# A change to a kernel

A Trainium2 kernel in raw Bass. Each change is traced through the code before it is run; then its result is given, and at the end why.

## The inputs

The reference program's inputs, by name, type and shape:

~~~text
x: float32 [1, 256, 512]
ctx_2048: float32 [1, 4096, 512]
L0_xattn_wq: float32 [512, 2048]
L0_xattn_wk: float32 [512, 512]
L0_xattn_wv: float32 [512, 512]
L0_xattn_wo: float32 [2048, 512]
L0_xattn_wk_ctx: float32 [512, 512]
L0_xattn_wv_ctx: float32 [512, 512]
L0_xattn_q_norm_w: float32 [128]
L0_xattn_k_norm_w: float32 [128]
L0_attn_W_in: float32 [2320, 512]
L0_attn_conv_w: float32 [1280, 4]
L0_attn_conv_b: float32 [1280]
L0_attn_dt_bias: float32 [16]
L0_attn_A_log: float32 [16]
L0_attn_D: float32 [16]
L0_attn_norm_weight: float32 [1024]
L0_attn_W_out: float32 [512, 1024]
L0_ffn_gate_w: float32 [512, 32]
L0_ffn_wg: float32 [32, 512, 192]
L0_ffn_wu: float32 [32, 512, 192]
L0_ffn_wd: float32 [32, 192, 512]
L0_ffn_sg: float32 [512, 384]
L0_ffn_su: float32 [512, 384]
L0_ffn_sd: float32 [384, 512]
~~~

## The kernel

This version passes the check below. Parts that the changes do not touch are left out, as marked.

~~~python
import numpy as np
import concourse.bass as bass
from concourse import mybir
F32 = mybir.dt.float32
F32R = mybir.dt.float32r
ALU = mybir.AluOpType
ACT = mybir.ActivationFunctionType
AX = mybir.AxisListType.X
P = 128
L, DM = 256, 512
TT = L // P
KD = DM // P
# ... lines 13 to 16 left out
REP = NH // NKV
TK = TC + L
KTILES = TK // P
NPAIR = KTILES // 2
CH = 512
NCHK = TC // CH + 1
# ... lines 23 to 27 left out
PIECE = 1024
# ... lines 29 to 34 left out
NEXP = 4
EXP_STEP = 1024
# ... lines 37 to 40 left out
DI, NS, MH, MP = 1024, 128, 16, 64
DX = DI + 2 * NS
DCONV = 4
PAD = DCONV - 1
NCT = DX // P
PAIRS = (8, 0, 2, 4, 6)
NE, FE, TOPK, FS = 32, 192, 6, 384
# ... lines 48 to 59 left out
    def take(self, name, shape, dtype=F32, parts=P):
        n = 4 * int(np.prod(shape))
        n = (n + 31) // 32 * 32
        assert self.used + n <= self.size, (name, self.used, n, self.size)
        t = self.nc.alloc_sbuf_tensor_at(name, [parts, *shape], dtype, offset=self.base + self.used)
        self.used += n
        return t
# ... lines 67 to 72 left out
    def wait_ge(self, sem, value):
        if self.seen.get(sem.name, 0) < value:
            self.seen[sem.name] = value
            self.e.wait_ge(sem, value)
class Plan:
# ... lines 78 to 122 left out
    def add(self, h, qt, c, bank=None):
        bank = self.next_bank() if bank is None else bank
# ... lines 125 to 151 left out
def build_program(nc, t):
    from contextlib import ExitStack
    ctx = ExitStack()
    with ctx:
        def sem(name):
            return ctx.enter_context(nc.semaphore(name))
# ... lines 158 to 165 left out
        bank = [ctx.enter_context(nc.psum_tensor(f"bank{i}", [P, 512], F32)) for i in range(8)]
# ... lines 167 to 169 left out
        keep = region["keep"]
        x_sb = keep.take("x_sb", [TT, DM])
        ident = keep.take("ident", [P])
# ... lines 173 to 176 left out
        stats = keep.take("stats", [TT, 6])
        moments = keep.take("moments", [TT, 2])
# ... lines 179 to 187 left out
        gate_w = keep.take("gate_w", [KD, NE])
# ... lines 189 to 235 left out
        w_xb = sp_.take("w_xb", [KD, 2 * NS + MH])
# ... lines 237 to 240 left out
        w_z = w_in.take("w_z", [KD, DI])
        w_xa = w_in.take("w_xa", [KD, DI])
        x_pad = m23.take("x_pad", [NCT, PAD + L])
        xc = m23.take("xc", [NCT, L])
        gate = m23.take("gate", [TT, DI])
        mv = region["s01"].again()
        w_out = mv.take("w_out", [DI // P, DM])
        decays = [mv.take(f"decays{i}", [MH, P]) for i in range(2)]
        mp = region["pt"].again()
        xdt = [mp.take(f"xdt{i}", [MH, MP]) for i in range(2)]
        state = mp.take("state", [DI])
        y = Region(nc, region["q"].base + 24576, 8192).take("y", [TT, DI])
        xD = Region(nc, region["v"].base + 24576, 8192).take("xD", [TT, DI])
        xds = Region(nc, region["k"].base + 5 * 6144, 4096).take("xds", [DI])
        ms = Region(nc, region["v"].base + 32768, 2048)
# ... lines 256 to 261 stand in the diff
        b_nat = keep.take("b_nat", [NS])
        junk = Region(nc, m23.base, 4096).take("junk", [DI])
        yT = Region(nc, m23.base + 4096, 8192).take("yT", [DI // P, L])
        ysum = keep.take("ysum", [TT, 1])
        yrs = keep.take("yrs", [TT, 1])
# ... lines 267 to 270 left out
        e_hl = [reg.take(f"e_hl{i}", [2, 3, 512], F32R) for i, reg in enumerate([hq, hq, hs, hs, fs])]
        over_xc = Region(nc, m23.base + 14464, 10240)
        fn = over_xc.take("fn", [TT, DM])
        fT = over_xc.take("fT", [KD, L])
        over_gate = Region(nc, m23.base + 24704, 8192)
        fT_parts = over_gate.take("fT_parts", [2, KD, L], F32R)
        fT_hl = [fT_parts[:, 0], fT_parts[:, 1]]
        comb = region["s01"].again().take("comb", [NE, L])
# ... lines 279 to 285 left out
        scores_x = fs.take("scores_x", [TT, NE + 2])
        replaced = fs.take("replaced", [TT, NE + 2])
        top = fs.take("top", [TT, 8])
        cw = fs.take("cw", [TT, NE])
        csum = fs.take("csum", [TT, 1])
        crec = fs.take("crec", [TT, 1])
        cT = fs.take("cT", [L], parts=NE)
        consts = sem("consts")
        ln_stat, ln_rstd, ln_out, ln_turned = sem("ln_stat"), sem("ln_rstd"), sem("ln_out"), sem("ln_turned")
# ... lines 295 to 297 left out
        x_in, sides_in, w_raw_in = sem("in_x"), sem("in_sides"), sem("in_w_raw")
        k_out, v_out = [sem(f"out_k{i}") for i in range(2)], [sem(f"out_v{i}") for i in range(2)]
        self_out = sem("out_self")
        k_in, v_in = [sem(f"in_k{i}_then_comb") for i in range(NPIECE)], [sem(f"in_v{i}_then_comb") for i in range(NPIECE)]
        small_in, w_xb_in = sem("in_small"), sem("in_w_xb")
        w_xa_in, w_z_in, w_out_in = sem("in_w_xa"), sem("in_w_z"), sem("in_w_out")
        e_in, c_out = ctx_in + first_in, sem("out_c")
        comb_in, comb_total = (k_in + v_in)[:NE // 4], 16 * NKV
        ctx_total = [16 * (NBATCH // NCR)] * NCR + [16] * BT
        out_sent = sem("out_x")
        wc_hi, wc_lo, ctx_hi, ctx_lo, ctx_proj = sem("wc_hi"), sem("wc_lo"), sem("ctx_hi"), sem("ctx_lo"), sem("ctx_proj")
        ksq_done, kssq_done, krs_done, kn_done = sem("ksq"), sem("kssq"), sem("krs"), sem("kn")
        v_hi, v_lo, k_turned, ks_hi, ks_lo, k_tail = sem("v_hi"), sem("v_lo"), sem("k_turned"), sem("ks_hi"), sem("ks_lo"), sem("k_tail")
        w_hi, w_lo, xnT_hi, xnT_lo, rope_done = sem("w_hi"), sem("w_lo"), sem("xnT_hi"), sem("xnT_lo"), sem("rope_done")
        own_proj, own_sq, own_ssq, own_rs, own_nm, own_rot = (sem("own_" + n) for n in ("proj", "sq", "ssq", "rs", "nm", "rot"))
        own_turned, own_hi, own_lo, vself_hi, vself_lo = (sem("own_" + n) for n in ("turned", "hi", "lo", "vhi", "vlo"))
        scored, maxed, nmax, expd, pturned = sem("scored"), sem("maxed"), sem("nmax"), sem("expd"), sem("pturned")
        p_hi, p_lo, pv, inv, spread, rden_done = sem("p_hi"), sem("p_lo"), sem("pv"), sem("inv"), sem("spread"), sem("rden_done")
        ho_sum = sem("ho_sum")
        ho, oT_hi, oT_lo = sem("ho"), sem("oT_hi"), sem("oT_lo")
        wo_hi_done, wo_lo_d, wo_lo_p, wo_done, x1 = sem("wo_hi_done"), sem("wo_lo_dve"), sem("wo_lo_pool"), sem("wo_done"), sem("x1")
        uT_done, ea_done, pads_w_out, zp, gated_z = (sem(n) for n in ("uT_done", "ea_done", "pads_w_out", "zp", "gated_z"))
# ... lines 320 to 325 stand in the diff
        gate_copied, gate_sum, up_copied, up_sum = sem("gate_copied"), sem("gate_sum"), sem("up_copied"), sem("up_sum")
        e_hi, e_lo, upped, silu, weighted, prod, act_hi, act_lo, downed, last_down, o_done = (
            sem(n) for n in ("e_hi", "e_lo", "upped", "silu", "weighted", "prod", "act_hi", "act_lo", "downed", "last_down", "o_done"))
        def own_index(n):
            return n if n < TT else n - TT
# ... lines 331 to 344 left out
                port.wait_ge(rden_done, prev[1] + 1)
        H15 = NH - 1
        BANK_X = {(0, 0): 2, (0, 1): 5, (1, 0): 7, (1, 1): 4}
        BANK_DEC = {(0, 0): (1, 3), (0, 1): (4, 6), (1, 0): (5, 1), (1, 1): (7, 0)}
        BANK_Y = {(0, 0): 3, (0, 1): 6, (1, 0): 6, (1, 1): 7}
        GATE_UP = ((0, 1), (2, 3), (6, 7))
        NUM = {(0, 0): 0, (0, 1): 1, (1, 0): 2, (1, 1): 3}
        v_, ex_, den2_, s_, s2_, ac_, rl_, dt_, dA_ = (d[:, :, :] for d in dtb)
        def pe_program(e):
            pe = Port(e)
            def three(dst, lhs, rhs, first=True, last=True):
                for m, (a, w) in enumerate(PRODUCTS):
                    done = e.matmul(dst, lhs(a), rhs(w), start=first and m == 0, stop=last and m == 2)
                return done
            def turn_rows(n, tt, src):
                b = 6 + tt
                for k in range(KD):
                    done = e.transpose(bank[b][:, k * P:(k + 1) * P], src[:, tt, k * P:(k + 1) * P], ident[:, :])
                done.then_inc(ln_turned, 1)
            def project(i):
# ... lines 365 to 368 left out
                for k in range(KD):
                    for n, (a, w) in enumerate(PRODUCTS):
# ... lines 371 to 407 left out
            for i in range(NT):
# ... lines 409 to 416 left out
                n, half = step_of(i)
# ... lines 418 to 421 left out
            def score(s):
                h, qt, c, b = plan.chunks[s]
                g, lo = h // REP, c * CH
# ... lines 425 to 569 left out
            for tt in range(TT):
                b, span = 6 + tt, slice(tt * P, (tt + 1) * P)
# ... lines 572 to 575 left out
            e.transpose(bank[0][:, 0:P], xc[:, 8, 0:P], ident[:, :]).then_inc(gm_bt, 1)
            def x_rows(tt, c, bank_sem, bank_count):
                b, span = BANK_X[tt, c], slice(tt * P, (tt + 1) * P)
                pe.wait_ge(xc_done, 6 + 4 * c)
                pe.wait_ge(bank_sem, bank_count)
                for i in range(4):
                    done = e.transpose(bank[b][:, i * P:(i + 1) * P], xc[:, 4 * c + i, span], ident[:, :])
                done.then_inc(xt, 1)
            def decay_rows(tt, c, q, bank_sem, bank_count):
                b, h0 = BANK_DEC[tt, c][q], 8 * c + 4 * q
                pe.wait_ge(cs_done, 1)
                pe.wait_ge(bank_sem, bank_count)
                for i in range(4):
                    done = e.transpose(bank[b][:, i * P:(i + 1) * P], cs[:, tt, h0 + i:h0 + i + 1].to_broadcast([P, P]), ident[:, :])
                done.then_inc(drow, 1)
            def y_rows(tt, c, bank_sem, bank_count):
                b = BANK_Y[tt, c]
                pe.wait_ge(dmask, NUM[tt, c] + 1)
                pe.wait_ge(xr, 2 * NUM[tt, c] + 1)
                pe.wait_ge(bank_sem, bank_count)
                for i in range(8):
                    h = 8 * c + i
# ... lines 598 to 606 stand in the diff
            x_rows(1, 0, gq, 2)
# ... lines 608 to 614 stand in the diff
            decay_rows(1, 0, 1, dsub_d, 1)
            y_rows(0, 0, dsub_a, 1)
            x_rows(1, 1, dsub_d, 2)
# ... lines 618 to 629 stand in the diff
                pe.wait_ge(bank_sem, bank_count)
# ... lines 631 to 680 stand in the diff
                                 start=k == 0, stop=False)
                        done = e.matmul(bank[b][:, 0:L], w[:, 1, m, k * P:(k + 1) * P], fT_parts[:, 0, k, :], start=False, stop=k == KD - 1)
                    done.then_inc(upped, 1)
            def down(j):
# ... lines 685 to 691 stand in the diff
                    if j == NFT - 1:
                        done.then_inc(last_down, 1)
# ... lines 694 to 707 stand in the diff
            for j in range(NFT - DOWN_LAG, NFT):
                down(j)
# ... lines 710 to 718 stand in the diff
                e.tensor_scalar(write_to[:, tt, :], x_sb[:, tt, :], moments[:, tt, 0:1], rstd[:, tt, :], ALU.subtract, ALU.mult).then_inc(ln_out, 1)
            def rest_of_k(i):
                slot, s, tb = (i // BT) % 2, i % BT, 4 + i % 2
                dve.wait_ge(ks_hi, i + 1)
                hi_at, lo_at = (k_stage[slot][:, :, j, s * P:(s + 1) * P] for j in range(2))
                e.scalar_tensor_tensor(out=lo_at, in0=bank[tb][:, :].rearrange("p (g t) -> p g t", g=NKV), scalar=k_w[:, 0:1], in1=hi_at,
                                       op0=ALU.mult, op1=ALU.subtract).then_inc(ks_lo, 1)
            def after(i):
# ... lines 727 to 730 left out
                e.tensor_scalar(k_ssq[z][:, :], k_ssq[z][:, :], 1.0 / HD, 1e-6, ALU.mult, ALU.add).then_inc(kssq_done, 1)
                dve.wait_ge(v_hi, i + 1)
                e.tensor_tensor(v_stage[slot][:, :, 1, s, :], bank[2 + z][:, :].rearrange("p (g d) -> p g d", g=NKV), v_stage[slot][:, :, 0, s, :],
                                ALU.subtract).then_inc(v_lo, 1)
                dve.wait_ge(krs_done, i + 1)
                e.tensor_tensor(heads(k_normed[z][:, :]), heads(bank[z][:, :]), per_head(k_rs[z][:, :]), ALU.mult).then_inc(kn_done, 1)
# ... lines 737 to 741 left out
            def own_split(n):
# ... lines 743 to 746 left out
                src = bank[7][:, :].rearrange("p (h t) -> p h t", h=4)
                hi, lo = (k_self[0][:, :, to], k_self[1][:, :, to]) if c == 0 else (qT[j][:, 4 * (c - 2):4 * (c - 1), to] for j in range(2))
# ... lines 749 to 775 left out
            for i in range(NT):
# ... lines 777 to 790 left out
                n, half = step_of(i)
# ... lines 792 to 797 left out
            def evict(s):
                h, qt, c, b = plan.chunks[s]
                row, lo = 2 * (h % 2) + qt, c * CH
# ... lines 801 to 817 left out
            def maximum(h, qt):
                row, m = 2 * (h % 2) + qt, 2 * h + qt
# ... lines 820 to 879 left out
            bias = dt_bias[:, :].unsqueeze(1).to_broadcast([P, TT, MH])
# ... lines 881 to 886 left out
            def softplus_steps():
# ... lines 888 to 901 left out
                yield e.scalar_tensor_tensor(out=ac_, in0=ac_, scalar=1.0, in1=s_, op0=ALU.add, op1=ALU.mult).then_inc(dtc, 1)
                yield e.tensor_scalar(rl_, v_, 0.0, None, ALU.max).then_inc(dtc, 1)
                dve.wait_ge(dtc, 16)
                yield e.scalar_tensor_tensor(out=dt_, in0=ac_, scalar=2.0, in1=rl_, op0=ALU.mult, op1=ALU.add).then_inc(dtc, 1)
                dve.wait_ge(dtc, 17)
                dve.wait_ge(ea_done, 1)
                yield e.scalar_tensor_tensor(out=dA_, in0=dt_, scalar=-1.0, in1=ea2, op0=ALU.mult, op1=ALU.mult).then_inc(dtc, 1)
            softplus = softplus_steps()
            for n, lo in enumerate(PAIRS):
                dve.wait_ge(xpad_done, n + 1)
                dve.wait_ge(pads_w_out, 1)
                for j in range(DCONV):
                    for i in range(2):
                        ct, z = lo + i, 2 * (n % 2) + i
                        if j == 0:
                            if n >= 2:
                                dve.wait_ge(xc_done, 2 * (n - 2) + i + 1)
                            e.tensor_scalar(conv_acc[z][:, :], x_pad[:, ct, 0:L], conv_w[:, ct, 0:1], None, ALU.mult).then_inc(conv, 1)
                        else:
                            dve.wait_ge(conv, 8 * n + 2 * (j - 1) + i + 1)
                            e.scalar_tensor_tensor(out=conv_acc[z][:, :], in0=x_pad[:, ct, j:j + L], scalar=conv_w[:, ct, j:j + 1], in1=conv_acc[z][:, :],
# ... lines 923 to 932 stand in the diff
            def x_rows(tt, c):
                b, hh, cc = BANK_X[tt, c], slice(8 * c, 8 * c + 8), slice(c * 512, (c + 1) * 512)
                src = bank[b][:, :].rearrange("p (h d) -> p h d", h=8)
                dve.wait_ge(xt, NUM[tt, c] + 1)
                dve.wait_ge(dtc, 17)
                e.tensor_tensor(xdt[tt][:, hh, :], src, dtb[7][:, tt, hh].unsqueeze(2).to_broadcast([P, 8, MP]), ALU.mult).then_inc(xr, 1)
                dve.wait_ge(xp, 5)
                e.tensor_tensor(xD[:, tt, cc].rearrange("p (h d) -> p h d", h=8), src, d_all[:, hh].unsqueeze(2).to_broadcast([P, 8, MP]),
                                ALU.mult).then_inc(xr, 1)
            def decay_rows(tt, c):
# ... lines 943 to 951 stand in the diff
                dve.wait_ge(gq, tt + 1)
                e.tensor_tensor(decays[tt][:, hh, :], decays[tt][:, hh, :], g_m[tt][:, :].unsqueeze(1).to_broadcast([P, 8, P]), ALU.mult).then_inc(dmask, 1)
            def y_rows(tt, c):
                b, cc, n = BANK_Y[tt, c], slice(c * 512, (c + 1) * 512), NUM[tt, c]
                dve.wait_ge(ydiag, n + 1)
                if tt:
                    dve.wait_ge(xD1, c + 1)
                else:
                    dve.wait_ge(xr, 2 * n + 2)
                e.tensor_tensor(y[:, tt, cc], bank[b][:, :], xD[:, tt, cc], ALU.add).then_inc(yrow, 1)
# ... lines 962 to 990 stand in the diff
            decay_rows(1, 0)
            mask_rows(0, 1)
            y_rows(0, 0)
# ... lines 994 to 1014 stand in the diff
                e.tensor_tensor(dst[:, 1], src[:, :, :], dst[:, 0], ALU.subtract).then_inc(e_lo, 1)
            def tokens_turned(tt):
                src = bank[6 + tt][:, :].rearrange("p (k t) -> p k t", k=KD)
                sl = slice(tt * P, (tt + 1) * P)
                dve.wait_ge(fT_h, tt + 1)
                e.tensor_tensor(fT_hl[1][:, :, sl], src, fT_hl[0][:, :, sl], ALU.subtract).then_inc(fT_l, 1)
                e.tensor_copy(fT[:, :, sl], src).then_inc(fT_l, 1)
            dve.wait_ge(x2, 1)
            layernorm(4, 0, fn)
            rest_of_e(0)
# ... lines 1025 to 1033 stand in the diff
                e.max(top[:, tt, :], scores_x[:, tt, :]).then_inc(topk, 1)
            for tt in range(TT):
                dve.wait_ge(topk, 1 + tt)
                e.tensor_copy(top[:, tt, TOPK:8], scores_x[:, tt, NE:NE + 2]).then_inc(topk, 1)
            for tt in range(TT):
                dve.wait_ge(topk, 3 + tt)
                e.match_replace(replaced[:, tt, :], top[:, tt, :], scores_x[:, tt, :], -4.0).then_inc(topk, 1)
            for tt in range(TT):
                dve.wait_ge(topk, 5 + tt)
                e.tensor_scalar(replaced[:, tt, 0:NE], replaced[:, tt, 0:NE], -3.0, None, ALU.is_lt).then_inc(topk, 1)
            for tt in range(TT):
                dve.wait_ge(topk, 7 + tt)
                e.tensor_tensor(cw[:, tt, :], replaced[:, tt, 0:NE], scores_x[:, tt, 0:NE], ALU.mult).then_inc(topk, 1)
            for tt in range(TT):
                dve.wait_ge(topk, 9 + tt)
                e.reduce_sum(csum[:, tt, :], cw[:, tt, :], AX).then_inc(topk, 1)
            for tt in range(TT):
                dve.wait_ge(topk, 11 + tt)
                e.tensor_scalar(csum[:, tt, :], csum[:, tt, :], 1e-20, None, ALU.add).then_inc(topk, 1)
            for tt in range(TT):
                dve.wait_ge(topk, 13 + tt)
# ... lines 1055 to 1058 left out
            def sum_gate(j):
# ... lines 1060 to 1063 left out
                e.tensor_tensor(hid[z][0][:, :], gate_2[z][:, :], bank[GATE_UP[j % 3][0]][:, 0:L], ALU.add).then_inc(gate_sum, 1)
            def sum_up(j):
# ... lines 1066 to 1069 left out
                e.tensor_tensor(up_w[z][:, :], up_2[z][:, :], bank[GATE_UP[j % 3][1]][:, 0:L], ALU.add).then_inc(up_sum, 1)
            def gate_up(j):
# ... lines 1072 to 1075 left out
                    dve.wait_ge(silu, j + 1)
                dve.wait_ge(up_sum, j + 1)
                if j >= 2:
                    dve.wait_ge(act_lo, j - 1)
                e.tensor_tensor(hid[z][1][:, :], hid[z][0][:, :], up_w[z][:, :], ALU.mult).then_inc(prod, 1)
# ... lines 1081 to 1087 stand in the diff
                    rest_of_act(j - 1)
                sum_up(j)
# ... lines 1090 to 1096 stand in the diff
            for tt in range(TT):
                dve.wait_ge(last_down, tt + 1)
                e.tensor_tensor(fn[:, tt, :], x_sb[:, tt, :], bank[4 + tt][:, :], ALU.add).then_inc(o_done, 1)
        def act_program(e):
            act = Port(e)
            def split_ctx(i):
# ... lines 1103 to 1109 left out
                e.copy(ctx_hl[z][:, 0], ctx_raw[b % NCR][:, s]).then_inc(ctx_hi, 1)
            def main_of_k(i):
# ... lines 1112 to 1117 left out
                e.activation(k_stage[slot][:, :, 0, s * P:(s + 1) * P], bank[tb][:, :].rearrange("p (g t) -> p g t", g=NKV), ACT.Copy,
                             scale=k_w[:, 0:1]).then_inc(ks_hi, 1)
# ... lines 1120 to 1162 left out
            for i in range(NT):
# ... lines 1164 to 1174 left out
                n, half = step_of(i)
# ... lines 1176 to 1186 left out
            def exponential(p):
                h, qt, i = plan.parts[p]
                row, z = 2 * (h % 2) + qt, h % 2
                lo, hi = i * EXP_STEP, (i + 1) * EXP_STEP if i < NEXP - 1 else (NCHK - 1) * CH + keys_of(qt, NCHK - 1)
# ... lines 1191 to 1205 left out
            for h in range(NH):
                z = h % 2
                for kk in range(NPAIR):
# ... lines 1209 to 1224 left out
                    if kk == SPREAD_AT:
                        act.wait_ge(spread, h + 1)
                        e.copy(rden_all[z][:, :], bank[plan.spread_bank[h]][:, 0:L]).then_inc(rden_done, 1)
# ... lines 1228 to 1233 left out
            e.activation(ea[:, :], a_log[:, :], ACT.Exp).then_inc(ea_done, 1)
            for tt in range(TT):
                act.wait_ge(ln_turned, 3 + tt)
                e.copy(uT[:, :, tt * P:(tt + 1) * P], bank[6 + tt][:, :].rearrange("p (k t) -> p k t", k=KD)).then_inc(uT_done, 1)
            act.wait_ge(dtc, 2)
            e.activation(ex_, ac_, ACT.Exp, scale=-1.0).then_inc(dt_exp, 1)
            def gate_z(tt, c):
                act.wait_ge(zp, 2 * tt + c + 1)
# ... lines 1242 to 1250 stand in the diff
            gate_z(1, 0)
# ... lines 1252 to 1265 stand in the diff
                    done = e.activation(decays[tt][:, h0 + i, :], bank[b][:, i * P:(i + 1) * P], ACT.Relu, bias=cs[:, tt, h0 + i:h0 + i + 1], scale=-1.0)
                done.then_inc(dsub_a, 1)
                rows = decays[tt][:, h0:h0 + 4, :]
                act.wait_ge(dsub_a, d + 1)
                e.activation(rows, rows, ACT.Exp, scale=-1.0).then_inc(dec_e, 1)
            def scale_of_y(tt):
                act.wait_ge(yrow, 4 * tt + 4)
                act.wait_ge(zp, 4)
                act.wait_ge(xp, 5)
                e.activation(junk[:, :], y[:, tt, :], ACT.Square, accum_out=ysum[:, tt, :]).then_inc(ysq_done, 1)
            decay_rows(0, 0)
            decay_rows(0, 1)
            for c in range(2):
                act.wait_ge(st_yo, c + 1)
                e.copy(state[:, c * 512:(c + 1) * 512], bank[(0, 2)[c]][:, :]).then_inc(bnat_st, 1)
            decay_rows(1, 0)
            decay_rows(1, 1)
            scale_of_y(0)
            scale_of_y(1)
            def main_of_e(j):
                act.wait_ge(e_in[j % NRAW], ctx_total[j % NRAW] + 16 * (j // NRAW + 1))
                if j >= NHL:
                    act.wait_ge(downed, j - NHL + 1)
                e.copy(e_hl[j % NHL][:, 0], e_raw[j % NRAW][:, :, :]).then_inc(e_hi, 1)
            def tokens_turned(tt):
                sl = slice(tt * P, (tt + 1) * P)
                act.wait_ge(ln_turned, 5 + tt)
# ... lines 1293 to 1304 stand in the diff
                    act.wait_ge(gate_sum, j - 1)
                e.copy(gate_2[j % 2][:, :], bank[GATE_UP[j % 3][0]][:, L:2 * L]).then_inc(gate_copied, 1)
            def copy_up(j):
                act.wait_ge(upped, 2 * j + 2)
                if j >= 2:
                    act.wait_ge(up_sum, j - 1)
                e.copy(up_2[j % 2][:, :], bank[GATE_UP[j % 3][1]][:, L:2 * L]).then_inc(up_copied, 1)
# ... lines 1312 to 1314 left out
            def main_of_act(j):
# ... lines 1316 to 1318 left out
                e.copy(act_hl[j % 3][0][:, :], hid[j % 2][1][:, :]).then_inc(act_hi, 1)
# ... lines 1320 to 1328 left out
        def pool_program(e):
# ... lines 1330 to 1358 left out
            for i in range(NT):
# ... lines 1360 to 1369 left out
                n, half = step_of(i)
# ... lines 1371 to 1374 left out
            def finish_head(h):
                pool.wait_ge(oT_hi, h + 1)
                e.tensor_tensor(outT[1][:, h, :], head_out[h % 2][:, :], outT[0][:, h, :], ALU.subtract).then_inc(oT_lo, 1)
            def rest_of_wo(i):
                if i % 2:
                    pool.wait_ge(wo_hi_done, i + 1)
                    e.tensor_tensor(wo_lo[:, i, :], wo_sb[:, i, :], wo_hi[:, i, :], ALU.subtract).then_inc(wo_lo_p, 1)
# ... lines 1382 to 1390 left out
            for tt in range(TT):
                inverse_std(2 + tt, tt)
            e.memset(x_pad[:, :, 0:PAD], 0.0).then_inc(pads_w_out, 1)
            pool.wait_ge(w_out_in, 16)
            pool.wait_ge(small_in, 112)
# ... lines 1396 to 1410 stand in the diff
                ex0, ex1 = expert_parts(j)
                half = hid[j % 2][0]
                pool.wait_ge(silu, j + 1)
                pool.wait_ge(comb_in[ex0 // 4], comb_total + 16)
                pool.wait_ge(comb_in[ex1 // 4], comb_total + 16)
                if ex0 == ex1:
                    done = e.tensor_tensor(half[:, :], half[:, :], comb[:, ex0, :], ALU.mult)
                else:
                    for p0, ex in ((0, ex0), (H2, ex1)):
                        done = e.tensor_tensor(half[p0:p0 + H2, :], half[p0:p0 + H2, :], comb[p0:p0 + H2, ex, :], ALU.mult)
                done.then_inc(weighted, 1)
        def sp_program(e):
# ... lines 1423 to 1449 left out
            def load_k(g, i, lo=None, hi=None):
                lo, hi = lo or i * PIECE, hi or min((i + 1) * PIECE, TK)
                e.dma_start(kT[:, :, lo:hi].bitcast(F32), k_spill[g][:, :, lo:hi].rearrange("l p t -> p l t")).then_inc(k_in[i], 16)
            def load_v(g, i):
                lo, hi = i * PIECE // P, min((i + 1) * PIECE, TK) // P
# ... lines 1455 to 1475 left out
            for i in range(NT):
# ... lines 1477 to 1482 left out
                n, half = step_of(i)
# ... lines 1484 to 1500 left out
            for h in range(NH):
                for kk in range(NPAIR):
# ... lines 1503 to 1511 left out
                    if n >= 0:
                        h0, k0 = divmod(n, NPAIR)
# ... lines 1514 to 1592 left out
    a["w_out"] = tiles(i["L0_attn_W_out"].T)
# ... lines 1594 to 1597 left out
    a["gate_w"] = tiles(i["L0_ffn_gate_w"])
# ... lines 1599 to 1623 left out
~~~

## The check

Each version is built for the chip and then run in the instruction-level simulator with its race detector on. The run must end, and the outputs must be finite and agree with the reference within bounds. A version can fail by a data race, a semaphore race, a deadlock, NaN or inf, wrong values, a read of memory that it has not written, or a refusal by the build. The simulator fills memory that was never written with NaN and refuses most reads of bytes that still belong to an earlier tile. The race detector takes semaphore waits and drains, with what follows from them, as order. Queue order serves between TensorE's matmuls and transposes, except in the row-tile case below; on another engine it does not order a compute instruction's write after an earlier compute instruction's read, whatever the distance. It also counts as data races, when nothing orders them, two engines on one PSUM bank and 32-partition quadrant, reads included; two matmuls from different row tiles of one tiling mode into one bank and quadrant; and two Pool instructions in which different Q7 cores both read or both write the same 16 partitions, the cores being counted from each operand's start partition. A wait on an engine's compute instruction covers its earlier compute instructions. Most reads of SBUF or PSUM bytes last written under another tensor's name are refused, padding included.

## Change 1, to the kernel above

~~~diff
--- before.py
+++ after.py
@@ -256,6 +256,7 @@
         conv_acc = [(ms if i < 2 else mv).take(f"conv_acc{i}", [L]) for i in range(4)]
         dtb = [keep.take(f"dt{i}", [TT, MH]) for i in range(9)]
         cs = keep.take("cs", [TT, MH])
+        ncs = keep.take("ncs", [TT, MH])
         ecs = keep.take("ecs", [MH])
         dec0 = keep.take("dec0", [MH])
         g_m = [keep.take(f"g_m{i}", [P]) for i in range(2)]
@@ -320,6 +321,7 @@
         dt_mm, dtc, dt_exp, xp, xpad_done, conv, xc_done = (sem(n) for n in ("dt_mm", "dtc", "dt_exp", "xp", "xpad_done", "conv", "xc_done"))
         cs_done, gm_bt, gq, bnat_st, xt, xr = (sem(n) for n in ("cs_done", "gm_bt", "gq", "bnat_st", "xt", "xr"))
         dec_exp, drow, dsub_d, dsub_a, dec_e, dmask = (sem(n) for n in ("dec_exp", "drow", "dsub_dve", "dsub_act", "dec_e", "dmask"))
+        xds_state = sem("xds_state")
         xds_off, st_yo, ydiag, yrow, xD1 = (sem(n) for n in ("xds_off", "st_yo", "ydiag", "yrow", "xD1"))
         y_turned, yT_done, ysq_done, ys2, yrs_done, yp, x2 = (sem(n) for n in ("y_turned", "yT_done", "ysq_done", "ys2", "yrs_done", "yp", "x2"))
         fT_h, fT_l, rl_ct, sg_done, sent, topk = (sem(n) for n in ("fT_h", "fT_l", "rl_ct", "sg_done", "sent", "topk"))
@@ -598,9 +600,9 @@
                     done = e.matmul(bank[b][:, i * MP:(i + 1) * MP], decays[tt][:, h, :], xdt[tt][:, h, :], start=True, stop=True)
                 done.then_inc(ydiag, 1)
             x_rows(0, 0, xpad_done, 3)
+            decay_rows(0, 0, 0, xpad_done, 5)
             project_z(1, 1)
-            x_rows(0, 1, cs_done, 2)
-            decay_rows(0, 0, 0, xpad_done, 5)
+            x_rows(0, 1, cs_done, 3)
             decay_rows(0, 0, 1, gated_z, 3)
             decay_rows(0, 1, 0, gated_z, 4)
             decay_rows(0, 1, 1, gq, 1)
@@ -608,7 +610,7 @@
             for c in range(2):
                 b = (0, 2)[c]
                 pe.wait_ge(bnat_st, 1)
-                pe.wait_ge(xds_off, c + 1)
+                pe.wait_ge(xds_state, c + 1)
                 pe.wait_ge(xr, 2)
                 e.matmul(bank[b][:, :], b_nat[:, :], xds[:, c * 512:(c + 1) * 512], start=True, stop=True).then_inc(st_yo, 1)
             decay_rows(1, 0, 0, xr, 4)
@@ -618,12 +620,6 @@
             y_rows(0, 1, dsub_a, 2)
             decay_rows(1, 1, 0, xr, 6)
             decay_rows(1, 1, 1, bnat_st, 2)
-            for c in range(2):
-                b = (2, 5)[c]
-                pe.wait_ge(bnat_st, 3)
-                if c:
-                    pe.wait_ge(dsub_d, 3)
-                e.matmul(bank[b][:, :], xc[:, 9, P:2 * P], state[:, c * 512:(c + 1) * 512], start=True, stop=True).then_inc(st_yo, 1)
             def turn_y(tt, c, bank_sem, bank_count):
                 b = ((1, 3), (0, 2))[tt][c]
                 pe.wait_ge(yrow, 2 * NUM[tt, c] + 2)
@@ -631,50 +627,72 @@
                 for i in range(4):
                     done = e.transpose(bank[b][:, i * P:(i + 1) * P], y[:, tt, (4 * c + i) * P:(4 * c + i + 1) * P], ident[:, :])
                 done.then_inc(y_turned, 1)
-            def project_y(tt, half):
-                b = 4 + tt
+            turn_y(0, 0, dsub_a, 3)
+            for c in range(2):
+                b = (2, 5)[c]
+                pe.wait_ge(bnat_st, 3)
+                if c:
+                    pe.wait_ge(dsub_d, 3)
+                e.matmul(bank[b][:, :], xc[:, 9, P:2 * P], state[:, c * 512:(c + 1) * 512], start=True, stop=True).then_inc(st_yo, 1)
+            def project_y(tt, half, turn_between=None):
+                b, last = 4 + tt, half == 1 and tt == TT - 1
                 pe.wait_ge(yT_done, 2 * tt + half + 1)
-                for k in range(4 * half, 4 * half + 4):
-                    done = e.matmul(bank[b][:, :], yT[:, k, tt * P:(tt + 1) * P], w_out[:, k, :], start=k == 0, stop=k == DI // P - 1)
-                if half:
-                    done.then_inc(yp, 1)
+                for lo, n in ((0, 256), (256, 256)) if last else ((0, 512),):
+                    for k in range(4 * half, 4 * half + 4):
+                        if turn_between and k == 4 * half + 2:
+                            turn_between()
+                        done = e.matmul(bank[b][:, lo:lo + n], yT[:, k, tt * P:(tt + 1) * P], w_out[:, k, lo:lo + n],
+                                        start=k == 0, stop=k == DI // P - 1 and lo + n == 512)
+                    if half:
+                        done.then_inc(yp, 1)
             def route_logits(tt):
                 pe.wait_ge(fT_l, 2 * tt + 2)
                 pe.wait_ge(small_in, 112)
-                pe.wait_ge(yT_done, 2)
+                pe.wait_ge(x2, 1)
                 for k in range(KD):
-                    done = e.matmul(bank[3][:, tt * NE:(tt + 1) * NE], fT[:, k, tt * P:(tt + 1) * P], gate_w[:, k, :], start=k == 0, stop=k == KD - 1)
+                    done = e.matmul(bank[4][:, tt * NE:(tt + 1) * NE], fT[:, k, tt * P:(tt + 1) * P], gate_w[:, k, :], start=k == 0, stop=k == KD - 1)
                 done.then_inc(rl_ct, 1)
-            turn_y(0, 0, dsub_a, 3)
             turn_y(0, 1, yrow, 1)
             pe.wait_ge(pads_w_out, 9)
             pe.wait_ge(xr, 8)
             project_y(0, 0)
             y_rows(1, 0, yrow, 4)
             y_rows(1, 1, dsub_d, 4)
-            project_y(0, 1)
-            turn_y(1, 0, dsub_a, 4)
-            turn_y(1, 1, xds_off, 3)
-            pe.wait_ge(xds_off, 4)
+            project_y(0, 1, turn_between=lambda: turn_y(1, 0, dsub_a, 4))
+            turn_y(1, 1, xds_off, 1)
+            pe.wait_ge(xds_off, 2)
             project_y(1, 0)
             pe.wait_ge(ln_out, 5)
             pe.wait_ge(yrow, 6)
             turn_rows(4, 0, fn)
             project_y(1, 1)
             route_logits(0)
+            def up_half(tt):
+                w = e_hl[0]
+                pe.wait_ge(e_lo, 1)
+                pe.wait_ge(yT_done, 4)
+                pe.wait_ge(fT_h, tt + 1)
+                for m, b in enumerate(GATE_UP[0]):
+                    for k in range(KD):
+                        e.matmul(bank[b][:, tt * P:(tt + 1) * P], w[:, 1, m, k * P:(k + 1) * P], fT_parts[:, 0, k, tt * P:(tt + 1) * P],
+                                 start=k == 0, stop=False)
+                pe.wait_ge(fT_l, 2 * tt + 1)
+                for m, b in enumerate(GATE_UP[0]):
+                    for k in range(KD):
+                        done = e.matmul(bank[b][:, :].rearrange("p (x t) -> p x t", x=2)[:, :, tt * P:(tt + 1) * P], w[:, 0, m, k * P:(k + 1) * P],
+                                        fT_parts[:, :, k, tt * P:(tt + 1) * P], start=False, stop=k == KD - 1)
+                    if tt:
+                        done.then_inc(upped, 1)
+            up_half(0)
             pe.wait_ge(ln_out, 6)
             pe.wait_ge(yrow, 8)
             turn_rows(5, 1, fn)
+            up_half(1)
             def up(j):
                 w = e_hl[j % NHL]
                 pe.wait_ge(e_lo, j + 1)
-                pe.wait_ge(fT_l, 3)
                 if j >= 3:
                     pe.wait_ge(prod, j - 2)
-                else:
-                    pe.wait_ge(yT_done, 4)
-                    if j == 1:
-                        pe.wait_ge(sg_done, 1)
                 for m, b in enumerate(GATE_UP[j % 3]):
                     for k in range(KD):
                         e.matmul(bank[b][:, :].rearrange("p (x t) -> p x t", x=2), w[:, 0, m, k * P:(k + 1) * P], fT_parts[:, :, k, :],
@@ -685,7 +703,7 @@
                 w = e_hl[j % NHL]
                 pe.wait_ge(act_lo, j + 1)
                 if j == 0:
-                    pe.wait_ge(x2, 2)
+                    pe.wait_ge(x2, 3)
                     pe.wait_ge(topk, 19)
                 for tt in range(TT):
                     done = three(bank[4 + tt][:, :], lambda a: act_hl[j % 3][a][:, tt * P:(tt + 1) * P], lambda d: w[:, d, 2, :], j == 0, j == NFT - 1)
@@ -694,14 +712,15 @@
                 if j < NFT - 1:
                     done.then_inc(downed, 1)
             for j in range(NFT):
-                up(j)
-                if j == 0:
+                if j:
+                    up(j)
+                else:
                     route_logits(1)
                 if j == 1:
                     pe.wait_ge(topk, 18)
-                    pe.wait_ge(x2, 2)
+                    pe.wait_ge(x2, 3)
                     for tt in range(TT):
-                        done = e.transpose(bank[4][0:NE, tt * P:(tt + 1) * P], cw[:, tt, :], ident[:, :])
+                        done = e.transpose(bank[5][0:NE, tt * P:(tt + 1) * P], cw[:, tt, :], ident[:, :])
                     done.then_inc(rl_ct, 1)
                 if j >= DOWN_LAG:
                     down(j - DOWN_LAG)
@@ -710,9 +729,10 @@
         def dve_program(e):
             dve = Port(e)
             def layernorm(n, tt, write_to):
-                e.bn_stats(stats[:, tt, :], x_sb[:, tt, :]).then_inc(ln_stat, 1)
+                if n < 5:
+                    e.bn_stats(stats[:, tt, :], x_sb[:, tt, :]).then_inc(ln_stat, 1)
                 dve.wait_ge(ln_stat, 3 * n + 1)
-                e.bn_aggr(moments[:, tt, :], stats[:, tt, :]).then_inc(ln_stat, 1)
+                e.bn_aggr(moments[:, tt, :], stats[:, tt, :] if n < 5 else stats[:, :, :]).then_inc(ln_stat, 1)
                 dve.wait_ge(ln_stat, 3 * n + 2)
                 e.tensor_scalar(shifted[:, tt, :], moments[:, tt, 1:2], 1e-5, None, ALU.add).then_inc(ln_stat, 1)
                 dve.wait_ge(ln_rstd, n + 1)
@@ -923,10 +943,12 @@
                                                    op0=ALU.mult, op1=ALU.add).then_inc(conv, 1)
                     for _ in range((1, 1, 2, 0, 0)[n]):
                         next(softplus)
-            dve.wait_ge(dt_mm, 2)
-            e.tensor_copy(cs[:, :, :].rearrange("p t h -> p (t h)"), bank[5][:, 0:TT * MH]).then_inc(cs_done, 1)
-            dve.wait_ge(cs_done, 1)
-            e.tensor_tensor(dec0[:, :], bank[5][:, 64:64 + MH], cs[:, 0, :], ALU.subtract).then_inc(cs_done, 1)
+                    if n == len(PAIRS) - 1 and j == 1:
+                        dve.wait_ge(dt_mm, 2)
+                        e.tensor_copy(cs[:, :, :].rearrange("p t h -> p (t h)"), bank[5][:, 0:TT * MH]).then_inc(cs_done, 1)
+                        e.tensor_scalar(ncs[:, :, :].rearrange("p t h -> p (t h)"), bank[5][:, 0:TT * MH], -1.0, None, ALU.mult).then_inc(cs_done, 1)
+                        dve.wait_ge(cs_done, 1)
+                        e.tensor_tensor(dec0[:, :], bank[5][:, 64:64 + MH], cs[:, 0, :], ALU.subtract).then_inc(cs_done, 1)
             for tt in range(TT):
                 dve.wait_ge(gm_bt, tt + 1)
                 e.tensor_tensor(g_m[tt][:, :], bank[6 + tt][:, 0:P], upto[:, :], ALU.mult).then_inc(gq, 1)
@@ -943,9 +965,8 @@
                 b, h0 = BANK_DEC[tt, c][0], 8 * c
                 dve.wait_ge(drow, 2 * NUM[tt, c] + 1)
                 dve.wait_ge(cs_done, 1)
-                for i in range(4):
-                    done = e.tensor_scalar(decays[tt][:, h0 + i, :], bank[b][:, i * P:(i + 1) * P], cs[:, tt, h0 + i:h0 + i + 1], 0.0, ALU.subtract, ALU.min)
-                done.then_inc(dsub_d, 1)
+                e.tensor_tensor(decays[tt][:, h0:h0 + 4, :], bank[b][:, :].rearrange("p (h l) -> p h l", h=4),
+                                cs[:, tt, h0:h0 + 4].unsqueeze(2).to_broadcast([P, 4, P]), ALU.min).then_inc(dsub_d, 1)
             def mask_rows(tt, c):
                 hh = slice(8 * c, 8 * c + 8)
                 dve.wait_ge(dec_e, 2 * NUM[tt, c] + 2)
@@ -962,29 +983,34 @@
                 dve.wait_ge(yrow, 2 * n + 1)
                 dve.wait_ge(gated_z, 2 * tt + 2)
                 e.tensor_tensor(y[:, tt, cc], y[:, tt, cc], gate[:, tt, cc], ALU.mult).then_inc(yrow, 1)
-            def turn_y(tt):
-                for c in range(2):
-                    b = ((1, 3), (0, 2))[tt][c]
-                    dve.wait_ge(y_turned, 2 * tt + c + 1)
-                    dve.wait_ge(xc_done, 10)
-                    e.tensor_copy(yT[:, 4 * c:4 * c + 4, tt * P:(tt + 1) * P], bank[b][:, :].rearrange("p (k t) -> p k t", k=4)).then_inc(yT_done, 1)
+            def turn_y(tt, c):
+                b = ((1, 3), (0, 2))[tt][c]
+                dve.wait_ge(y_turned, 2 * tt + c + 1)
+                dve.wait_ge(xc_done, 10)
+                e.tensor_copy(yT[:, 4 * c:4 * c + 4, tt * P:(tt + 1) * P], bank[b][:, :].rearrange("p (k t) -> p k t", k=4)).then_inc(yT_done, 1)
             def scale_of_y(tt):
                 dve.wait_ge(ysq_done, tt + 1)
                 e.tensor_scalar(ysum[:, tt, :], ysum[:, tt, :], 1.0 / DI, 1e-5, ALU.mult, ALU.add).then_inc(ys2, 1)
             def second_sum(tt):
-                dve.wait_ge(yp, tt + 1)
-                dve.wait_ge(yrs_done, tt + 1)
-                e.scalar_tensor_tensor(out=x_sb[:, tt, :], in0=bank[4 + tt][:, :], scalar=yrs[:, tt, :], in1=x_sb[:, tt, :],
-                                       op0=ALU.mult, op1=ALU.add).then_inc(x2, 1)
+                if tt == 0:
+                    dve.wait_ge(yp, 1)
+                    dve.wait_ge(yrs_done, 1)
+                    e.scalar_tensor_tensor(out=x_sb[:, 0, :], in0=bank[4][:, :], scalar=yrs[:, 0, :], in1=x_sb[:, 0, :],
+                                           op0=ALU.mult, op1=ALU.add).then_inc(x2, 1)
+                    return
+                dve.wait_ge(yrs_done, 2)
+                dve.wait_ge(ln_stat, 15)
+                for i in range(2):
+                    cols = slice(256 * i, 256 * i + 256)
+                    dve.wait_ge(yp, 2 + i)
+                    e.scalar_tensor_tensor(out=x_sb[:, 1, cols], in0=bank[5][:, cols], scalar=yrs[:, 1, :], in1=x_sb[:, 1, cols],
+                                           op0=ALU.mult, op1=ALU.add).then_inc(x2, 1)
+                    dve.wait_ge(x2, 2 + i)
+                    done = e.bn_stats(stats[:, i, :], x_sb[:, 1, cols])
+                done.then_inc(ln_stat, 1)
             x_rows(0, 0)
             x_rows(0, 1)
             decay_rows(0, 0)
-            for c in range(2):
-                hh = slice(8 * c, 8 * c + 8)
-                dve.wait_ge(xr, 2 * c + 1)
-                dve.wait_ge(dec_exp, 1)
-                e.tensor_tensor(xds[:, c * 512:(c + 1) * 512].rearrange("p (h d) -> p h d", h=8), xdt[0][:, hh, :],
-                                dec0[:, hh].unsqueeze(2).to_broadcast([P, 8, MP]), ALU.mult).then_inc(xds_off, 1)
             decay_rows(0, 1)
             mask_rows(0, 0)
             x_rows(1, 0)
@@ -994,21 +1020,23 @@
             x_rows(1, 1)
             y_rows(0, 1)
             decay_rows(1, 1)
+            turn_y(0, 0)
             for c in range(2):
                 b, cc, hh = (2, 5)[c], slice(c * 512, (c + 1) * 512), slice(8 * c, 8 * c + 8)
                 dve.wait_ge(st_yo, c + 3)
+                dve.wait_ge(xds_state, 2)
                 dve.wait_ge(dec_exp, 2)
                 e.tensor_tensor(xds[:, cc].rearrange("p (h d) -> p h d", h=8), bank[b][:, :].rearrange("p (h d) -> p h d", h=8),
                                 ecs[:, hh].unsqueeze(2).to_broadcast([P, 8, MP]), ALU.mult).then_inc(xds_off, 1)
-            turn_y(0)
+            turn_y(0, 1)
             mask_rows(1, 0)
             mask_rows(1, 1)
             scale_of_y(0)
             y_rows(1, 0)
             y_rows(1, 1)
+            turn_y(1, 0)
+            scale_of_y(1)
             second_sum(0)
-            turn_y(1)
-            scale_of_y(1)
             def rest_of_e(j):
                 src, dst = e_raw[j % NRAW], e_hl[j % NHL]
                 dve.wait_ge(e_hi, j + 1)
@@ -1025,9 +1053,9 @@
             rest_of_e(1)
             tokens_turned(0)
             second_sum(1)
-            dve.wait_ge(x2, 2)
             layernorm(5, 1, fn)
             tokens_turned(1)
+            rest_of_e(2)
             dve.wait_ge(sg_done, 1)
             dve.wait_ge(sent, 2)
             for tt in range(TT):
@@ -1081,7 +1109,6 @@
             def rest_of_act(j):
                 dve.wait_ge(act_hi, j + 1)
                 e.tensor_tensor(act_hl[j % 3][1][:, :], hid[j % 2][1][:, :], act_hl[j % 3][0][:, :], ALU.subtract).then_inc(act_lo, 1)
-            rest_of_e(2)
             for j in range(NFT):
                 sum_gate(j)
                 if j:
@@ -1090,7 +1117,7 @@
                 gate_up(j)
                 if j == 0:
                     dve.wait_ge(rl_ct, 3)
-                    e.tensor_copy(cT[:, :], bank[4][0:NE, 0:L]).then_inc(topk, 1)
+                    e.tensor_copy(cT[:, :], bank[5][0:NE, 0:L]).then_inc(topk, 1)
                 if 1 <= j and j + 2 < NFT:
                     rest_of_e(j + 2)
             rest_of_act(NFT - 1)
@@ -1242,9 +1269,13 @@
                 e.activation(gate[:, tt, c * 512:(c + 1) * 512], bank[(3, 4)[c]][:, :], ACT.Silu).then_inc(gated_z, 1)
             gate_z(0, 0)
             gate_z(0, 1)
+            def pad_x(n):
+                act.wait_ge(xp, n + 1)
+                e.copy(x_pad[:, PAIRS[n]:PAIRS[n] + 2, PAD:], bank[n % 3][:, :].rearrange("p (c t) -> p c t", c=2)).then_inc(xpad_done, 1)
+            pad_x(0)
             for n, lo in enumerate(PAIRS):
-                act.wait_ge(xp, n + 1)
-                e.copy(x_pad[:, lo:lo + 2, PAD:], bank[n % 3][:, :].rearrange("p (c t) -> p c t", c=2)).then_inc(xpad_done, 1)
+                if n + 1 < len(PAIRS):
+                    pad_x(n + 1)
                 for i in range(2):
                     act.wait_ge(conv, 8 * n + 7 + i)
                     e.activation(xc[:, lo + i, :], conv_acc[2 * (n % 2) + i][:, :], ACT.Silu, bias=conv_b[:, lo + i:lo + i + 1]).then_inc(xc_done, 1)
@@ -1252,14 +1283,16 @@
             act.wait_ge(gm_bt, 3)
             e.copy(b_nat[:, :], bank[0][:, 0:P]).then_inc(bnat_st, 1)
             gate_z(1, 1)
-            act.wait_ge(cs_done, 2)
+            act.wait_ge(cs_done, 3)
             e.activation(dec0[:, :], dec0[:, :], ACT.Exp).then_inc(dec_exp, 1)
             e.activation(ecs[:, :], cs[:, 1, :], ACT.Exp).then_inc(dec_exp, 1)
             def decay_rows(tt, c):
                 d = NUM[tt, c]
                 act.wait_ge(dsub_d, d + 1)
-                rows = decays[tt][:, 8 * c:8 * c + 4, :]
-                e.activation(rows, rows, ACT.Exp, scale=1.0).then_inc(dec_e, 1)
+                for i in range(4):
+                    row = decays[tt][:, 8 * c + i, :]
+                    done = e.activation(row, row, ACT.Exp, bias=ncs[:, tt, 8 * c + i:8 * c + i + 1], scale=1.0)
+                done.then_inc(dec_e, 1)
                 h0, b = 8 * c + 4, BANK_DEC[tt, c][1]
                 act.wait_ge(drow, 2 * d + 2)
                 for i in range(4):
@@ -1293,12 +1326,15 @@
                 act.wait_ge(yrow, 8)
                 e.copy(fT_hl[0][:, :, sl], bank[6 + tt][:, :].rearrange("p (k t) -> p k t", k=KD)).then_inc(fT_h, 1)
             main_of_e(0)
+            act.wait_ge(y_turned, 4)
+            act.wait_ge(yT_done, 3)
+            e.copy(yT[:, 4:8, P:2 * P], bank[2][:, :].rearrange("p (k t) -> p k t", k=4)).then_inc(yT_done, 1)
             main_of_e(1)
             tokens_turned(0)
+            main_of_e(2)
             tokens_turned(1)
             act.wait_ge(rl_ct, 2)
-            e.activation(scores_x[:, :, 0:NE], bank[3][:, 0:TT * NE].rearrange("p (t e) -> p t e", t=TT), ACT.Sigmoid).then_inc(sg_done, 1)
-            main_of_e(2)
+            e.activation(scores_x[:, :, 0:NE], bank[4][:, 0:TT * NE].rearrange("p (t e) -> p t e", t=TT), ACT.Sigmoid).then_inc(sg_done, 1)
             def copy_gate(j):
                 act.wait_ge(upped, 2 * j + 1)
                 if j >= 2:
@@ -1396,15 +1432,21 @@
             for k in range(DI // P):
                 e.tensor_tensor(w_out[:, k, :], w_out[:, k, :], nw[:, k:k + 1].to_broadcast([P, DM]), ALU.mult).then_inc(pads_w_out, 1)
             for c in range(2):
+                hh = slice(8 * c, 8 * c + 8)
+                pool.wait_ge(xr, 2 * c + 1)
+                pool.wait_ge(dec_exp, 1)
+                e.tensor_tensor(xds[:, c * 512:(c + 1) * 512].rearrange("p (h d) -> p h d", h=8), xdt[0][:, hh, :],
+                                dec0[:, hh].unsqueeze(2).to_broadcast([P, 8, MP]), ALU.mult).then_inc(xds_state, 1)
+            for c in range(2):
                 cc = slice(c * 512, (c + 1) * 512)
-                pool.wait_ge(xds_off, c + 3)
+                pool.wait_ge(xds_off, c + 1)
                 e.tensor_tensor(xD[:, 1, cc], xD[:, 1, cc], xds[:, cc], ALU.add).then_inc(xD1, 1)
             for tt in range(TT):
                 pool.wait_ge(ys2, tt + 1)
                 e.tensor_tensor(yrs[:, tt, :], ysum[:, tt, :], power[:, 0:1], ALU.pow).then_inc(yrs_done, 1)
             inverse_std(4, 0)
             inverse_std(5, 1)
-            pool.wait_ge(yp, 2)
+            pool.wait_ge(yp, 3)
             for i in range(2):
                 e.memset(scores_x[:, :, NE + i:NE + i + 1], -1.0 - i).then_inc(sent, 1)
             for j in range(NFS, NFT):
~~~

### Trace

1. Hunks in order.
- New `ncs` [TT, MH] in `keep`; new semaphore `xds_state`.
- PE: `decay_rows(0,0,0)` (bank 1) moves before `project_z(1,1)`; `x_rows(0,1)` (bank 5) waits `cs_done` 3.
- PE: state matmuls (banks 0, 2) wait `xds_state`.
- PE: offset matmuls (banks 2, 5) move behind `turn_y(0,0)`; `project_y(1,1)` splits into column halves of bank 5, so `yp` ends at 3; `route_logits` moves from bank 3 to bank 4; `turn_y(1,0)` is issued inside `project_y(0,1)`; new `up_half` on banks 0, 1 replaces `up(0)`; waits dropped from `up`.
- PE: `x2` waits become 3; the `cw` transpose goes to bank 5.
- DVE: `layernorm(5)` aggregates two half statistics; the `cs`/`ncs`/`dec0` block moves into the conv loop; `decay_rows` becomes one `min`; `turn_y` per (tt, c); `second_sum(1)` in halves; the first `xds` product leaves; `rest_of_e(2)` earlier; `cT` reads bank 5.
- ACT: `pad_x` one pair ahead; Exp with bias `ncs`; new copy of bank 2 into `yT`; `main_of_e(2)` earlier; Sigmoid reads bank 4.
- Pool: takes the first `xds` product; waits renumbered.

2. `cs_done`: 1 is `cs`, 2 is `ncs`, 3 is `dec0`. ACT waits for 3 before it first reads `ncs`. PE overwrites bank 5 after 3, the last read. exp(min(b, cs) − cs) equals exp(min(b − cs, 0)), so the values hold.

3. `xds`. Pool writes after `xr` 1 or 3 and `dec_exp` 1, all operands in SBUF. PE reads after `xds_state` c+1. DVE overwrites after `st_yo` c+3, which covers both PE reads, and `xds_state` 2. Pool's sum waits `xds_off` c+1. Consistent. `xds_off` now ends at 2, and PE waits for 1 (bank 2) and 2 (bank 5) match.

4. Cycle around `turn_y(0,0)`? PE needs `yrow` 2 and `dsub_a` 3. DVE issues `y_rows(0,0)` earlier. ACT's `decay_rows(1,0)` needs `dsub_d` 3 and `drow` 6, both earlier in their queues; the state copies before it need `st_yo` 2, which needs Pool's `xds_state`, which needs `xr` 3 and `dec_exp` 1, all early. DVE's `turn_y(0,0)` follows `decay_rows(1,1)`, needing `drow` 7, issued before PE's `turn_y(0,0)`. No cycle. Bank 1 was last read by ACT as `BANK_DEC[1,0][1]`, count `dsub_a` 3: ordered.

5. `yT_done`: DVE gives (0,0), (0,1), (1,0) = 1, 2, 3; ACT gives 4 after waiting for 3, so the increments are ordered. ACT's copy writes `yT[:, 4:8, P:2P]` over old `x_pad` bytes; `yT_done` 3 follows DVE's `xc_done` 10 wait. `junk` is bytes 0 to 4096 of the region, `yT` 4096 onward: disjoint. Bank 2 is read by ACT after `y_turned` 4.

6. Tail order. PE: `project_y(0,1)` with `turn_y(1,0)` at k=6, needing `yrow` 6 and `dsub_a` 4. DVE `y_rows(1,0)` needs `ydiag` 3 (issued earlier) and `xD1` 1. The transpose goes to bank 0, the open group is in bank 4, so its written-bits stay. DVE `turn_y(1,0)`, `scale_of_y(1)` (ACT needs `yrow` 8), `second_sum(0)` (`yp` 1). ACT `main_of_e(0)` needs a DMA only; its `yT` copy needs PE `turn_y(1,1)`, which needs `yrow` 8. DVE `rest_of_e(1)` needs `main_of_e(1)` after that copy: satisfied without a loop.

7. Bank 5 split. `project_y(1,0)` runs k 0..3 over 512 columns, `start` at k=0. `project_y(1,1)`: lo=0, k 4..7 into columns 0:256, `start` false, bits set, accumulates, then `yp` becomes 2. lo=256, k 4..7 into columns 256:512 of the same bank, then `yp` becomes 3. Sums are right. Who reads meanwhile? `second_sum(1)`, i=0: `dve.wait_ge(yp, 2 + i)` is `yp` ≥ 2, then reads `bank[5][:, 0:256]` on all 128 partitions. The four matmuls into `bank[5][:, 256:512]` carry no wait on DVE and come after the `yp` 2 increment. Directly, they are unordered with that read. The Trainium skill, "PSUM — Partial Sum Buffer", states that two engines on one bank and quadrant collide even at disjoint columns, and the check counts this.

8. Is there an indirect order? Before the read DVE runs `tokens_turned(0)`, waiting `fT_h` 1, from ACT after `ln_turned` 5, from PE `turn_rows(4,0,fn)`. That is issued before `project_y(1,1)`, so it covers none of those matmuls. `yrs_done` 2 comes from Pool via `ys2` 2; `ln_stat` 15 is DVE's own. `rest_of_e(1)` waits on ACT's `e_hi` 2, whose PE knowledge is `y_turned` 4, also earlier. Lines 1025 to 1033 are all in the diff: `rest_of_e(1)`, `tokens_turned(0)`, `second_sum(1)`, with no further wait. In the other direction, PE's lo=256 matmuls have seen only `yT_done` 4, `ln_out` 5 and `yrow`, all before the read; `x2` 2 is never awaited there. So the DVE read of bank 5 under `yp` 2 and the PE writes that raise `yp` 3 have no order on any schedule: a bank conflict.

9. Earlier candidates? `pad_x(n+1)` needs `xp` n+2; PE's projection loop is left out, so its waits cannot be checked. The printed `x_rows(0,0, xpad_done, 3)` and `decay_rows(0,0,0, xpad_done, 5)` keep their counts, as `pad_x` order is unchanged. DVE's `dt_mm` 2 wait now sits at n=4, j=1; the lines that raise `dt_mm` are left out. `softplus` steps in the loop total 4·(1+1+2) = 16, done by n=2, so DVE's contribution is not blocked. PE's `decay_rows(0,0,0)` needs `cs_done` 1, and `project_z(1,1)` behind it feeds only ACT's later `gate_z(1,1)`; no printed cycle.

10. Bank 4. `route_logits(0)` waits `x2` 1, DVE's read in `second_sum(0)`. The Sigmoid reads after `rl_ct` 2; `down(0)` waits `topk` 19, downstream of `sg_done`. The second `start` clears bits only, after group 0 finished. Ordered. Bank 5 transposes wait `x2` 3.

11. `up_half`. tt=0: `start` clears the bank's bits, columns 0:128 are written, then the second set adds on 0:128 and overwrites 256:384 at k=0, where bits are clear. tt=1 repeats on 128:256 and 384:512, leaving tt=0 data intact. Values follow the written-bits. Banks 0 and 1 are free after `yT_done` 4, which implies 3. `upped` rises by 2, as before. Dropped waits in `up`: `fT_l` 3 and `yT_done` 4 are seen in `up_half(1)`; `sg_done` guarded bank 3, no longer used by the Sigmoid. `up(2)` writes banks 6, 7 after `route_logits(1)` waited `fT_l` 4.

12. Statistics. `bn_stats` into `stats[:, 0, :]` waits `ln_stat` 15, covering layernorm 4's `bn_aggr`. The second carries `ln_stat` 16, which covers the first; `bn_aggr` waits 3·5+1 = 16. Counts agree. The halves are equal at 256. The builder's shape rule for a [P, 2, 6] `bn_aggr` input is not printed, and the Trainium skill does not say.

13. Weighing. No deadlock or wrong value follows from the printed lines. The bank 5 conflict of steps 7 and 8 is unordered on every schedule and matches a case the detector names. A refusal at `bn_aggr` or a hang in left-out lines would come earlier but has no printed support. The forecast is a data race on bank 5 in `second_sum(1)`.

Verdict before the run: it fails with a data race (chance of passing: 7 in 100).

### Result

The version failed with a data race.

~~~text
PsumBankConflict: PSUM bank conflict (core 0): DVE READ(bank5) and the earlier PE WRITE(bank5) both use PSUM bank 5, partitions 0-31, and nothing orders them: the earlier instruction is PE instruction #4441 and engine DVE is only synchronized with PE instructions through #4437.
Prior Instruction I-5699 :  PE Matmult out=[dt.float32@bank5_set+256:[[512, 128], [1, 256]]] in=[dt.float32@w_out_157_set+3840:[[4096, 128], [1, 256]], dt.float32@yT_187_set+1920:[[2048, 128], [1, 128]]] start_tensor_calc=False stop_tensor_calc=True tile_size=(128, 128) tile_position=(0, 0)  update:S[yp]++1
Current Instruction I-9232 : DVE TensorScalarPtr wait:S[yp]>=2 out=[dt.float32@x_sb_49_set+512:[[1024, 128], [1, 256]]] in=[dt.float32@bank5_set:[[512, 128], [1, 256]], dt.float32@yrs_189_set+1:[[2, 128], [1, 1]], dt.float32@x_sb_49_set+512:[[1024, 128], [1, 256]]] op0=AluOpType.mult reverse0=False op1=AluOpType.add reverse1=False apply_transpose=False is_tensor_scalar_addr=False is_scalar_tensor_tensor=True is_tensor_tensor_scan=False negate_second_output=False  update:S[x2]++1
~~~

## Trying a fix

Steps 7 and 8 found this. I-5699 is the matmul into `bank5_set+256` that raises `yp` to 3; I-9232 is `second_sum(1)` reading `bank5_set` under `yp` 2, with DVE synchronized only through PE #4437 and not #4441. The second half needs another bank: bank 3, drained by `yT_done` 2.

~~~diff
--- before.py
+++ after.py
@@ -636,12 +636,12 @@
                 e.matmul(bank[b][:, :], xc[:, 9, P:2 * P], state[:, c * 512:(c + 1) * 512], start=True, stop=True).then_inc(st_yo, 1)
             def project_y(tt, half, turn_between=None):
-                b, last = 4 + tt, half == 1 and tt == TT - 1
+                parts = ((5, 0, 256), (3, 256, 256)) if tt else ((4, 0, 512),)
                 pe.wait_ge(yT_done, 2 * tt + half + 1)
-                for lo, n in ((0, 256), (256, 256)) if last else ((0, 512),):
+                for b, lo, n in parts:
                     for k in range(4 * half, 4 * half + 4):
                         if turn_between and k == 4 * half + 2:
                             turn_between()
                         done = e.matmul(bank[b][:, lo:lo + n], yT[:, k, tt * P:(tt + 1) * P], w_out[:, k, lo:lo + n],
-                                        start=k == 0, stop=k == DI // P - 1 and lo + n == 512)
+                                        start=k == 0, stop=k == DI // P - 1)
                     if half:
                         done.then_inc(yp, 1)
@@ -1004,5 +1004,5 @@
                     cols = slice(256 * i, 256 * i + 256)
                     dve.wait_ge(yp, 2 + i)
-                    e.scalar_tensor_tensor(out=x_sb[:, 1, cols], in0=bank[5][:, cols], scalar=yrs[:, 1, :], in1=x_sb[:, 1, cols],
+                    e.scalar_tensor_tensor(out=x_sb[:, 1, cols], in0=bank[(5, 3)[i]][:, cols], scalar=yrs[:, 1, :], in1=x_sb[:, 1, cols],
                                            op0=ALU.mult, op1=ALU.add).then_inc(x2, 1)
                     dve.wait_ge(x2, 2 + i)
~~~

Bank 5 is complete at `yp` 2 and bank 3 at `yp` 3, so neither is written while DVE reads it. Each bank opens its own group at k=0. `project_y(1, 0)` waits `yT_done` 3, after DVE's last read of bank 3. `up(1)` reuses bank 3 behind `fT_l` 3 in `up_half(1)`, which follows `second_sum(1)`. Counts stay. Faults later in the run, as in `bn_aggr` or a left-out wait on `yp`, remain the risk. Chance of passing: 80 in 100.

The patched version stopped with an error in the simulator.

~~~text
RuntimeError: I-5721: start=False matmul into bank0 accumulates into some of its elements and overwrites others (their has_written bits differ): an earlier matmul of the group wrote a different footprint
~~~

### A second try, on top of the first

The bank 5 conflict is gone; a second fault that it hid now shows. I-5721 is a `start=False` matmul into bank 0, which by its footprint is in `up_half(0)`. There the first set, opened by `start=k == 0`, clears the bank's bits and sets those of columns 0:128 alone. The second set then writes 0:128 and 256:384 through the `(x t)` view: at k=0 the former accumulates and the latter overwrites. Step 11 counted that mixture as sound, but the simulator refuses it. `up_half(1)` repeats it on 128:256 and 384:512, and bank 1 likewise. The opening matmul has to cover the group's whole footprint, as in `up`: the wide set first with `start=k == 0`, then the narrow one accumulating. Both token halves stay separate, and `fT_l` must be awaited before the wide set.

~~~diff
--- before.py
+++ after.py
@@ -673,13 +673,13 @@
                 pe.wait_ge(yT_done, 4)
                 pe.wait_ge(fT_h, tt + 1)
-                for m, b in enumerate(GATE_UP[0]):
-                    for k in range(KD):
-                        e.matmul(bank[b][:, tt * P:(tt + 1) * P], w[:, 1, m, k * P:(k + 1) * P], fT_parts[:, 0, k, tt * P:(tt + 1) * P],
-                                 start=k == 0, stop=False)
                 pe.wait_ge(fT_l, 2 * tt + 1)
                 for m, b in enumerate(GATE_UP[0]):
                     for k in range(KD):
-                        done = e.matmul(bank[b][:, :].rearrange("p (x t) -> p x t", x=2)[:, :, tt * P:(tt + 1) * P], w[:, 0, m, k * P:(k + 1) * P],
-                                        fT_parts[:, :, k, tt * P:(tt + 1) * P], start=False, stop=k == KD - 1)
+                        e.matmul(bank[b][:, :].rearrange("p (x t) -> p x t", x=2)[:, :, tt * P:(tt + 1) * P], w[:, 0, m, k * P:(k + 1) * P],
+                                 fT_parts[:, :, k, tt * P:(tt + 1) * P], start=k == 0, stop=False)
+                for m, b in enumerate(GATE_UP[0]):
+                    for k in range(KD):
+                        done = e.matmul(bank[b][:, tt * P:(tt + 1) * P], w[:, 1, m, k * P:(k + 1) * P], fT_parts[:, 0, k, tt * P:(tt + 1) * P],
+                                        start=False, stop=k == KD - 1)
                     if tt:
                         done.then_inc(upped, 1)
~~~

Each wide opening sets both column ranges, so every later matmul in its group only accumulates. The second half's `start` clears bits of finished columns, not their data, as `route_logits` already relies on. `upped` still rises once per bank, and `fT_l` 1 or 3 was already awaited inside the same call, so no wait cycle appears. The remaining risk is a later fault: earlier `main_of_e(2)` staging, bank 4 logits, or the half statistics. Chance of passing: 80 in 100.

The patched version passed the check.

The pass confirms that two banks remove the conflict and that groups opened by the wide set are accepted; it was not run on a chip. The first try cures the bank conflict; the second removes the mixture that the simulator refused. It gives up the low-weight products that `up_half(1)` could begin before `fT_l` 3; in `up_half(0)` nothing is given up, as `route_logits(0)` had already waited for `fT_l` 2. "by its footprint is in `up_half(0)`" is inferred: the message prints no columns, though program order agrees. "has to cover the group's whole footprint" is too strong: wide k=0 matmuls split by columns were not tried. "The second half needs another bank" is too strong as well: a wait for `yp` 3 before the first read would also order the accesses, at the price of the early start (not tried).

## Why change 1 failed

The rule for the first fault is that of the Trainium skill, "PSUM — Partial Sum Buffer": disjoint columns do not separate two engines. Before the change, one `yp` increment followed all eight matmuls of the bank.

The second rule is the simulator's: in this kernel a `start=False` matmul may not find the written-bits set on some of its elements and clear on others. The old `up(0)` met it by opening with the wide set. That page has the chip add or overwrite element by element, so the refusal is no proof of wrong sums there.

A chip would be harmed by the first fault when the accesses overlap (not run): that page gives status 1004 and mostly wrong data for colliding reads.

The trace in hindsight. The forecast was right. Steps 7 and 8 decided it. Step 11 missed the second fault: it follows the bits correctly, through the elements that add and those that overwrite, but the simulator refuses one matmul that does both. Step 11 is right in "`sg_done` guarded bank 3, no longer used by the Sigmoid": the Sigmoid read bank 3 before the change and now reads bank 4. Steps 9 and 12 rested on left-out lines and an unknown shape rule; the patched version passed with the `bn_aggr` input as written and without a hang.

To carry over. When a matmul group is split by columns so that a reader can start on the first part, check that the remaining parts go to another PSUM bank or quadrant, that the reader waits for the last write, or that the remaining writes wait for the read; disjoint columns of one bank do not separate two engines. When the matmuls of a group differ in footprint, check also, for the simulator, that each `start=False` one finds its bits all set or all clear.
